# A change to a kernel

A Trainium2 kernel in raw Bass. Each change is traced through the code before it is run; then its result is given, and at the end why.

## The inputs

From the reference program:

~~~python
kernel_name = 'mk_recurrent_d1_jaxref_r4_5c5fb3'
~~~

The reference program's inputs, by name, type and shape:

~~~text
L0_attn_x: float32 [32, 512, 256]
L0_attn_x_proj_w: float32 [64, 256]
L0_attn_dt_proj_w: float32 [256, 32]
L0_attn_dt_proj_b: float32 [256]
L0_attn_A_log: float32 [256, 16]
L0_attn_D: float32 [256]
L0_attn_x_proj_b_w: float32 [64, 256]
L0_attn_dt_proj_b_w: float32 [256, 32]
L0_attn_dt_proj_b_b: float32 [256]
L0_attn_A_b_log: float32 [256, 16]
L0_attn_D_b: float32 [256]
L0_ffn_Wp1: float32 [256, 128]
L0_ffn_bp1: float32 [128]
L0_ffn_Wp2: float32 [128, 8]
L0_ffn_bp2: float32 [8]
L0_ffn_W1: float32 [8, 256, 512]
L0_ffn_b1: float32 [8, 512]
L0_ffn_W2: float32 [8, 512, 256]
L0_ffn_b2: float32 [8, 256]
L0_ffn_Wo: float32 [256, 256]
L0_ffn_bo: float32 [256]
~~~

## The kernel

This version passes the check below. Parts that the changes do not touch are left out, as marked.

~~~python
import concourse.bass as bass
from concourse import mybir
from contextlib import ExitStack
def mamba_moe_block(nc, x, xw_f, dtw_f, dtb_f, alog_f, d_f, xw_b, dtw_b, dtb_b, alog_b, d_b,
                    wp1, bp1, wp2, bp2, w1, b1, w2, b2, wo, bo,
                    w2o_dram, bias_dram, b_dram, out):
    f32, bf16, u32 = mybir.dt.float32, mybir.dt.bfloat16, mybir.dt.uint32
    f32r = mybir.dt.float32r
    ALU, ACT = mybir.AluOpType, mybir.ActivationFunctionType
    NB, T, D = x.shape
    P = 128
    DT = D // P
    C = T // P
    N = alog_f.shape[1]
    R = dtw_f.shape[1]
    NE, _, F = w1.shape
    FT = F // P
    STEPS = 2 * N
    UNITS = 13
    RING = 4
    DSLOTS = 2
    HSLOTS = 4
    GROUP = 2
    GROUPS = STEPS // GROUP
    GRING = 4
    MEAN, SCALE, SHIFT, NORM = 0, 1, 5, 6
    TRANS, XNT, PROJECT, HIGH, LOW = (7, 8), (8, 9), (9, 10), 11, 12
    EXPAND, ABS = (14, 15, 16, 17), (15, 16, 17, 18)
    EXP, SQUARE, QUAD, LN = (17, 30), (19, 33), (21, 34), (23, 32)
    POLY, LOG1P, STEPSIZE, DX = (26, 39), (25, 39), (26, 41), (30, 45)
    FFN_IN, HIDDEN, GELU = (18, 19, 20, 21, 22, 23, 24, 25), (20, 22, 24, 26), 27
    FFN_OUT, GATE = (28, 29, 30, 31, 33, 34, 35, 36), (33, 38)
    Y_OUT, Y_RESIDUAL = 1, 6
    EPS = 1e-5
    LN_SLACK = 7e-8
    SQ_SCALE, SQ_SHIFT, SQ_REST = 3 ** -0.5, -(3 ** 0.5) / 4, 13 / 16
    ctx = ExitStack()
    with ctx:
        def sb(name, shape, dt=f32):
            return ctx.enter_context(nc.sbuf_tensor(name, shape, dt))
        def pb2(name, shape):
            return ctx.enter_context(nc.psum_tensor(name, shape, f32))
        def sem(name):
            return ctx.enter_context(nc.semaphore(name))
        ident = sb("ident", [P, P])
        selector = sb("selector", [P, 2 * N], f32r)
        ones_row = sb("ones_row", [1, P])
        eps = sb("eps", [P, 1])
        sq_shift = sb("sq_shift", [P, 1])
        sq_rest = sb("sq_rest", [P, 1])
        xw_raw = sb("xw_raw", [P, D])
        dtw_raw = sb("dtw_raw", [P, 2, DT, P])
        wx = sb("wx", [P, DT, P])
# ... lines 54 to 105 left out
        low = sb("low", [P, T], f32r)
        dbc = sb("dbc", [P, 2, 2, T], f32r)
        ex = sb("ex", [P, 2, DT, T])
        poly = sb("poly", [P, 2, DT, T])
        lg = sb("lg", [P, 2, DT, T])
        delta = sb("delta", [P, 2, 2, DT, T])
        dx = sb("dx", [P, 2, 2, DT, T])
        w1_sb = sb("w1_sb", [P, DT, F])
# ... lines 114 to 119 left out
        projected = sb("projected", [P, T])
        b_sb = sb("b_sb", [P, GRING, GROUP, T])
        bx = sb("bx", [P, RING, DT, T])
        hs = sb("hs", [P, HSLOTS, DT, T])
        hc = sb("hc", [P, RING, DT, T])
# ... lines 125 to 138 left out
        s_ident0, s_ident, s_const, s_sel = (sem(n) for n in ("ident0", "ident_ready", "const_ready", "sel_ready"))
# ... lines 140 to 145 left out
        s_pf, s_hid = sem("front_unit_ready"), sem("hidden_copied")
        s_hi, s_lo = sem("high_done"), sem("low_done")
        s_abs, s_relu, s_ex, s_sq, s_lg = (sem(n) for n in ("abs_done", "relu_done", "ex_done", "square_done", "lg_done"))
        s_poly, s_min, s_delta, s_dx = (sem(n) for n in ("poly_done", "log1p_done", "delta_done", "dx_done"))
        s_gelu, s_zz, s_gate = (sem(n) for n in ("gelu_done", "zz_done", "gate_done"))
        s_dbc, s_quad = sem("dbc_moved"), sem("quadratic_done")
        s_sqr = sem("newton_operands")
        s_nwt, s_xnwt = sem("newton_steps"), sem("router_newton_steps")
        s_wo, s_dsum = sem("wo_loaded"), sem("skip_weights_summed")
# ... lines 155 to 157 left out
        s_proj, s_bstored = sem("projected_copied"), sem("b_stored")
        s_bsb, s_bx = [sem(f"b_loaded{i}") for i in range(GRING)], sem("bx_done")
        s_decay, s_scan, s_cps, s_hc, s_red = (sem(n) for n in ("decay_done", "scan_done", "c_psum", "hc_done", "sum_states_done"))
        s_edge, s_diag = sem("segment_edges"), sem("skip_diagonal")
        s_passed = sem("wait_passed")
        s_yg, s_out, s_store = sem("yg_done"), sem("out_done"), sem("stored")
        def wait(eng, s, value):
            if not isinstance(value, int) or value > 0:
                eng.wait_ge(s, value)
        def wait_alone(eng, s, value):
            if not isinstance(value, int) or value > 0:
                eng.wait_ge(s, value)
                eng.sem_inc(s_passed, 1)
        def rows(body):
            def run(eng):
                for par in range(2):
                    body(par, par, False)
                if NB > 4:
                    with eng.Fori(1, NB // 2 - 1) as i:
                        for par in range(2):
                            body(i * 2 + par, par, False)
                for par in range(2):
                    body(NB - 2 + par, par, par == 1)
            return run
# ... lines 182 to 187 left out
        def one(view, row):
            return view[row] if isinstance(row, int) else view[bass.ds(row, 1)].squeeze(0)
        block = ctx.enter_context(nc.Block())
        @block.sync
        def _(sp):
# ... lines 193 to 231 left out
            def load_expert(row):
                wait_alone(sp, s_pf, row * UNITS)
                wait_alone(sp, s_gelu, row)
                sel = sp.value_load(expert_row[0:1, row:row + 1] if isinstance(row, int) else expert_row[0:1, bass.ds(row, 1)],
                                    min_val=0, max_val=NE - 1)
                sp.dma_start(w1_sb[:, :, :], one(w1_v, sel)).then_inc(s_w, 16)
                sp.dma_start(w2o_sb[:, :, :], one(w2o_v, sel)).then_inc(s_w, 16)
                sp.dma_start(b1_sb[:, :], one(b1_v, sel), allow_slow_non_contiguous=True).then_inc(s_w, 16)
                sp.dma_start(bias3[:, :], one(bias_dram, sel)).then_inc(s_w, 16)
            def load_x(row):
                wait_alone(sp, s_xn, row * C)
                sp.dma_start(xin[:, :, :], one(x_rows, row)).then_inc(s_x, 16)
            def store(row):
                wait_alone(sp, s_out, row + 1)
                sp.dma_start(one(out_rows, row), og[:, :, :]).then_inc(s_store, 16)
            def load_residual(row):
                wait_alone(sp, s_out, row)
                sp.dma_start(xres[:, :, :], one(x_rows, row)).then_inc(s_xr, 16)
            def move_bc(row, par):
                wait_alone(sp, s_cps, (row - 1) * STEPS)
                wait_alone(sp, s_lo, row + 1)
                for g in range(2):
                    for a, part in enumerate((high, low)):
                        sp.dma_start(dbc[64 * a:64 * a + 64, par, g, :].bitcast(f32),
                                     part[64 * g:64 * g + 64, :].bitcast(f32)).then_inc(s_dbc, 16)
                wait_alone(sp, s_proj, row + 1)
                for g in range(2):
                    sp.dma_start(b_dram[par, g], projected[64 * g + R:64 * g + R + N, :]).then_inc(s_bstored, 16)
            def load_b(row, par, j):
                wait_alone(sp, s_bx, row * STEPS + (j - GRING + 1) * GROUP)
                if j == 0:
                    wait_alone(sp, s_bstored, row * 32 + 32)
                g, n = j * GROUP // N, j * GROUP % N
                sp.dma_start(b_sb[:, j % GRING, :, :].rearrange("p n t -> p (n t)"),
                             b_dram[par, g, n:n + GROUP, :].rearrange("(a n) t -> a (n t)", a=1).broadcast_to([P, GROUP * T])
                             ).then_inc(s_bsb[j % GRING], 16)
            load_expert(0)
            load_x(1)
            move_bc(0, 0)
            for j in range(GRING - 1):
                load_b(0, 0, j)
            def body(row, par, last):
                first, second_last = isinstance(row, int) and row == 0, isinstance(row, int) and row == NB - 2
                for i in range(GROUPS):
                    j = i + GRING - 1
                    if j < GROUPS:
                        load_b(row, par, j)
                    elif not last:
                        load_b(row + 1, 1 - par, j - GROUPS)
                    if i * GROUP == 8:
                        if not first:
                            store(row - 1)
                        load_residual(row)
                        if not last:
                            load_expert(row + 1)
                    if i * GROUP == 12 and not last:
                        if not second_last:
                            load_x(row + 2)
                        move_bc(row + 1, 1 - par)
# ... lines 291 to 294 left out
        def _(pool):
            nc.gpsimd.memset(ident[:, :], 0.0).then_inc(s_ident0, 1)
            nc.gpsimd.memset(ones_row[:, :], 1.0).then_inc(s_const, 1)
            nc.gpsimd.memset(eps[:, :], EPS).then_inc(s_const, 1)
            nc.gpsimd.memset(half_eps[:, :], -0.5 * EPS).then_inc(s_const, 1)
            nc.gpsimd.memset(sq_shift[:, :], SQ_SHIFT).then_inc(s_const, 1)
            nc.gpsimd.memset(sq_rest[:, :], SQ_REST).then_inc(s_const, 1)
            nc.gpsimd.memset(ones3[:, :], 1.0).then_inc(s_const, 1)
            nc.gpsimd.memset(dtw_raw[:, :, :, :], 0.0).then_inc(s_dtz, 1)
            pool.wait_ge(s_ident0, 1)
            nc.gpsimd.affine_select(out=ident[:, :], in_=ident[:, :], compare_op=ALU.not_equal, fill=1.0, base=0,
                                    pattern=[[-1, P]], channel_multiplier=1).then_inc(s_ident, 1)
            def step_x(row, par, g):
                pool.wait_ge(s_delta, row * 2 + g + 1)
                pool.wait_ge(s_xnT, row * 2 + 2)
                wait(pool, s_bx, (row - 1) * STEPS)
                nc.gpsimd.tensor_tensor(dx[:, par, g, :, :], delta[:, par, g, :, :], xnT[:, par, :, :], ALU.mult).then_inc(s_dx, 1)
            def polynomial(row, g):
                pool.wait_ge(s_quad, row * 2 + g + 1)
                nc.gpsimd.tensor_tensor(poly[:, g, :, :], poly[:, g, :, :], ex[:, g, :, :], ALU.mult).then_inc(s_poly, 1)
            def times_b(row, par, s):
                g = s // N
                if s % GROUP == 0:
                    j = s // GROUP
                    pool.wait_ge(s_bsb[j % GRING], (row * (GROUPS // GRING) + j // GRING) * 16 + 16)
                if s % N == 0:
                    pool.wait_ge(s_dx, row * 2 + g + 1)
                wait(pool, s_scan, row * STEPS + s - RING + 1)
                nc.gpsimd.tensor_tensor(bx[:, s % RING, :, :], dx[:, par, g, :, :],
                                        b_sb[:, s // GROUP % GRING, s % GROUP, :].unsqueeze(1).broadcast_to([P, DT, T]),
                                        ALU.mult).then_inc(s_bx, 1)
            def residual(row):
                pool.wait_ge(s_yg, row + 1)
                pool.wait_ge(s_xr, row * 16 + 16)
                nc.gpsimd.tensor_tensor(og[:, :, :], og[:, :, :], xres[:, :, :], ALU.add).then_inc(s_out, 1)
            def shift_of(row):
                wait_alone(pool, s_sqr, row * 3 + 3)
                wait(pool, s_xn, row * C)
                G = nc.gpsimd
                G.tensor_tensor(nwt[:, :], rsq[:, :], nvar[:, :], ALU.mult).then_inc(s_nwt, 1)
                wait_alone(pool, s_nwt, row * 3 + 1)
                G.tensor_scalar(nwt[:, :], nwt[:, :], 1.5, None, ALU.add).then_inc(s_nwt, 1)
                pool.wait_ge(s_nwt, row * 3 + 2)
                G.tensor_tensor(rs[:, :], nwt[:, :], rs[:, :], ALU.mult).then_inc(s_nwt, 1)
                pool.wait_ge(s_nwt, row * 3 + 3)
                G.tensor_tensor(shift[:, :], nmean[:, :], rs[:, :], ALU.mult).then_inc(s_shift, 1)
            def front(row, par, s):
                if s == SHIFT:
                    shift_of(row)
                if s in POLY:
                    polynomial(row, POLY.index(s))
                if s in DX:
                    step_x(row, par, DX.index(s))
            for s in range(STEPS):
                front(0, 0, s)
            def body(row, par, last):
                for s in range(STEPS):
                    times_b(row, par, s)
                    front(row, par, s + STEPS)
                    if not last:
                        front(row + 1, 1 - par, s)
                    if s == Y_RESIDUAL and not (isinstance(row, int) and row == 0):
                        residual(row - 1)
# ... lines 358 to 360 left out
        def _(act):
            A = nc.scalar.activation
            exp_ln = "natural_log_exp_and_others"
            act.preload_act_table_set(exp_ln)
            def normalise_scale(row):
                act.wait_ge(s_mv, row * C + C)
                wait(act, s_shift, row)
                A(lnv[:, :], mv[:, :, 1], ACT.Ln, bias=eps[:, :]).then_inc(s_ln, 1)
                A(nvar[:, :], mv[:, :, 1], ACT.Identity, scale=-0.5, bias=half_eps[:, :]).then_inc(s_sqr, 1)
                A(nmean[:, :], mv[:, :, 0], ACT.Identity, scale=-1.0).then_inc(s_sqr, 1)
                act.wait_ge(s_ln, row + 1)
                A(rs[:, :], lnv[:, :], ACT.Exp, scale=-0.5).then_inc(s_rs, 1)
                act.wait_ge(s_rs, row + 1)
                A(rsq[:, :], rs[:, :], ACT.Square).then_inc(s_sqr, 1)
            def normalise(row):
                act.wait_ge(s_shift, row + 1)
                wait(act, s_zz, row * 2)
                for c in range(C):
                    A(xn[:, c, :], xin[:, c, :], ACT.Identity, scale=rs[:, c:c + 1], bias=shift[:, c:c + 1]).then_inc(s_xn, 1)
            def copy_xnT(row, par, k):
                act.wait_ge(s_pf, row * UNITS + k + 1)
                if k == 0:
                    wait(act, s_red, (row - 2) * STEPS + 1)
                    wait(act, s_dx, (row - 1) * 2)
                A(xnT[:, par, k, :], fps[:, :], ACT.Copy).then_inc(s_xnT, 1)
            def high_part(row):
                act.wait_ge(s_pf, row * UNITS + 3)
                wait(act, s_dbc, row * 64)
                A(high[:, :], fps[:, :], ACT.Copy).then_inc(s_hi, 1)
                wait(act, s_bstored, row * 32)
                A(projected[:, :], fps[:, :], ACT.Copy).then_inc(s_proj, 1)
            def absolute(row, par, q):
                g, k = q // DT, q % DT
                act.wait_ge(s_pf, row * UNITS + 4 + q)
                wait(act, s_poly, (row - 1) * 2 + g + 1)
                bank = fps
                A(ex[:, g, k, :], bank[:, :], ACT.Abs, bias=dtb[:, g, k:k + 1]).then_inc(s_abs, 1)
                wait(act, s_dx, (row - 1) * 2)
                wait(act, s_decay, (row - 1) * 2 * STEPS)
                A(delta[:, par, g, k, :], bank[:, :], ACT.Relu, bias=dtb[:, g, k:k + 1]).then_inc(s_relu, 1)
            def exp_abs(row, g):
                act.wait_ge(s_abs, row * 4 + 2 * g + 2)
                A(ex[:, g, :, :], ex[:, g, :, :], ACT.Exp, scale=-1.0).then_inc(s_ex, 1)
            def log_one_plus(row, g):
                act.wait_ge(s_ex, row * 2 + g + 1)
                wait(act, s_delta, (row - 1) * 2 + g + 1)
                A(lg[:, g, :, :], ex[:, g, :, :], ACT.Ln, bias=1.0).then_inc(s_lg, 1)
            def square(row, g):
                act.wait_ge(s_ex, row * 2 + g + 1)
                wait(act, s_min, (row - 1) * 2 + g + 1)
                A(poly[:, g, :, :], ex[:, g, :, :], ACT.Square, scale=SQ_SCALE, bias=sq_shift[:, :]).then_inc(s_sq, 1)
            def quadratic(row, g):
                act.wait_ge(s_sq, row * 2 + g + 1)
                A(poly[:, g, :, :], poly[:, g, :, :], ACT.Identity, bias=sq_rest[:, :]).then_inc(s_quad, 1)
            def hidden(row, j):
                act.wait_ge(s_pf, row * UNITS + 8 + j)
                if j == 0:
                    act.wait_ge(s_w, row * 64 + 64)
                A(hT[:, j, :], fps[:, :], ACT.Identity, bias=b1_sb[:, j:j + 1]).then_inc(s_hid, 1)
            def gelu(row):
                act.wait_ge(s_hid, row * FT + FT)
                A(hT[:, :, :], hT[:, :, :], ACT.Gelu).then_inc(s_gelu, 1)
            def silu(row):
                act.wait_ge(s_zz, row * 2 + 2)
                wait(act, s_yg, row)
                A(gate[:, :, :], zz[:, :, :], ACT.Silu).then_inc(s_gate, 1)
            def front(row, par, s):
                if s == SCALE:
                    normalise_scale(row)
                if s == NORM:
                    normalise(row)
                if s in XNT:
                    copy_xnT(row, par, XNT.index(s))
                if s == HIGH:
                    high_part(row)
                if s in ABS:
                    absolute(row, par, ABS.index(s))
                if s in EXP:
                    exp_abs(row, EXP.index(s))
                if s in SQUARE:
                    square(row, SQUARE.index(s))
                if s in QUAD:
                    quadratic(row, QUAD.index(s))
                if s in LN:
                    log_one_plus(row, LN.index(s))
                if s in HIDDEN:
                    hidden(row, HIDDEN.index(s))
                if s == GELU:
                    gelu(row)
            def copy_w2o(pair):
                for a in range(2):
                    wait(act, s_w2st[a], pair * 16)
                    for h in range(2):
                        act.wait_ge(s_w2o, pair * 4 + 2 * a + h + 1)
                        A(w2o_st[a][:, 2 * h:2 * h + 2, :], w2o_ps[a][h][:, :].rearrange("p (j d) -> p j d", j=2),
                          ACT.Copy).then_inc(s_w2oc, 1)
            act.wait_ge(s_const, 6)
            for pair in range(NE // 2):
                copy_w2o(pair)
                if pair == 0:
                    act.wait_ge(s_rv, 2)
                    A(xl_ln[:, :], xl_mv[:, 1:2], ACT.Ln, bias=eps[0:NB, :]).then_inc(s_ra, 1)
                    act.wait_ge(s_ra, 1)
                    A(xl_rs[:, :], xl_ln[:, :], ACT.Exp, scale=-0.5).then_inc(s_ra, 1)
                    for s in range(SCALE + 1):
                        front(0, 0, s)
                if pair == 1:
                    act.wait_ge(s_rv, 3)
                    A(xnl[:, :], xl[:, :], ACT.Identity, scale=xl_rs[:, :], bias=xl_shift[:, :]).then_inc(s_ra, 1)
                    for s in range(SCALE + 1, NORM + 1):
                        front(0, 0, s)
# ... lines 472 to 485 left out
            def make_decay(row, par, s):
                g, n = s // N, s % N
                if n == 0:
                    act.wait_ge(s_delta, row * 2 + g + 1)
                wait(act, s_scan, row * STEPS + s - DSLOTS + 1)
                later, edge = (1, 0) if g == 0 else (0, T - 1)
                if n < DSLOTS:
                    A(dps[s % DSLOTS][:, later, edge:edge + 1], eps[:, :], ACT.Identity, scale=0.0).then_inc(s_edge, 1)
                for k in range(DT):
                    cols = slice(0, T) if k != later else slice(1, T) if g == 0 else slice(0, T - 1)
                    A(dps[s % DSLOTS][:, k, cols], delta[:, par, g, k, cols], ACT.Exp, scale=rate[:, g, k, n:n + 1]).then_inc(s_decay, 1)
            act.wait_ge(s_rate, 1)
            for s in range(DSLOTS):
                make_decay(0, 0, s)
            def body(row, par, last):
                for s in range(STEPS):
                    if s + DSLOTS < STEPS:
                        make_decay(row, par, s + DSLOTS)
                    elif not last:
                        make_decay(row + 1, 1 - par, s + DSLOTS - STEPS)
                    front(row, par, s + STEPS)
                    if not last:
                        front(row + 1, 1 - par, s)
                    if s == GELU:
                        silu(row)
                        act.preload_act_table_set(exp_ln)
            rows(body)(act)
        @block.vector
        def _(dve):
            V = nc.vector
            dve.wait_ge(s_ident, 1)
            V.tensor_tensor(selector[:, :], ident[:, R:64], ident[:, 64 + R:P], ALU.add).then_inc(s_sel, 1)
            def mean_variance(row):
                dve.wait_ge(s_x, row * 16 + 16)
                wait(dve, s_shift, row)
                for c in range(C):
                    V.bn_stats(stats[:, c, :], xin[:, c, :]).then_inc(s_bn, 1)
                wait_alone(dve, s_bn, row * C + C)
                for c in range(C):
                    V.bn_aggr(mv[:, c, :], stats[:, c, :]).then_inc(s_mv, 1)
            def low_part(row):
                dve.wait_ge(s_proj, row + 1)
                V.tensor_tensor(low[:, :], fps[:, :], high[:, :], ALU.subtract).then_inc(s_lo, 1)
            def log1p(row, g):
                dve.wait_ge(s_lg, row * 2 + g + 1)
                dve.wait_ge(s_poly, row * 2 + g + 1)
                V.scalar_tensor_tensor(lg[:, g, :, :], lg[:, g, :, :], LN_SLACK, poly[:, g, :, :],
                                       ALU.add, ALU.min).then_inc(s_min, 1)
            def step_size(row, par, g):
                dve.wait_ge(s_min, row * 2 + g + 1)
                dve.wait_ge(s_relu, row * 4 + 2 * g + 2)
                V.tensor_tensor(delta[:, par, g, :, :], lg[:, g, :, :], delta[:, par, g, :, :], ALU.add).then_inc(s_delta, 1)
            def gate_input(row, v):
                dve.wait_ge(s_pf, row * UNITS + 12 + v)
                if v == 0:
                    wait(dve, s_gate, row)
                V.scalar_tensor_tensor(zz[:, 2 * v:2 * v + 2, :], fps[:, :].rearrange("p (c d) -> p c d", c=2), 0.3,
                                       xn[:, 2 * v:2 * v + 2, :], ALU.mult, ALU.add).then_inc(s_zz, 1)
            def front(row, par, s):
                if s == MEAN:
                    mean_variance(row)
                if s == LOW:
                    low_part(row)
                if s in LOG1P:
                    log1p(row, LOG1P.index(s))
                if s in STEPSIZE:
                    step_size(row, par, STEPSIZE.index(s))
                if s in GATE:
                    gate_input(row, GATE.index(s))
            def output(row):
                dve.wait_ge(s_red, row * STEPS + STEPS)
                dve.wait_ge(s_gate, row + 1)
                wait(dve, s_store, row * 16)
                V.tensor_tensor(og[:, :, :], yps[:, :, :], gate[:, :, :], ALU.mult).then_inc(s_yg, 1)
            def times_c(row, s):
                dve.wait_ge(s_scan, row * STEPS + s + 1)
                dve.wait_ge(s_cps, row * STEPS + s + 1)
                wait(dve, s_red, row * STEPS + s - RING + 1)
                V.tensor_tensor(hc[:, s % RING, :, :], hs[:, s % HSLOTS, :, :],
                                cps[:, :].unsqueeze(1).broadcast_to([P, DT, T]), ALU.mult).then_inc(s_hc, 1)
            def scan(row, s):
                g, n = s // N, s % N
                u = slice(None) if g == 0 else slice(None, None, -1)
                dve.wait_ge(s_bx, row * STEPS + s + 1)
                if n < DSLOTS:
                    dve.wait_ge(s_edge, row * 2 * DSLOTS + g * DSLOTS + n + 1)
                dve.wait_ge(s_decay, row * DT * STEPS + DT * s + DT)
                wait(dve, s_hc, row * STEPS + s - HSLOTS + 1)
                V.tensor_tensor_scan(hs[:, s % HSLOTS, :, :].rearrange("p k t -> p (k t)")[:, u],
                                     dps[s % DSLOTS][:, :, :].rearrange("p k t -> p (k t)")[:, u],
                                     bx[:, s % RING, :, :].rearrange("p k t -> p (k t)")[:, u], 0.0,
                                     ALU.mult, ALU.add).then_inc(s_scan, 1)
            def copy_w2T(pair):
                for a in range(2):
                    for h in range(2):
                        dve.wait_ge(s_w2T, pair * 4 + 2 * a + h + 1)
                        V.tensor_copy(w2T_sb[:, h, :], w2T_ps[h]).then_inc(s_w2Tc, 1)
# ... lines 583 to 643 left out
            def body(row, par, last):
                for s in range(STEPS):
                    scan(row, s)
                    if s == Y_OUT and not (isinstance(row, int) and row == 0):
                        output(row - 1)
                    if s:
                        times_c(row, s - 1)
                    front(row, par, s + STEPS)
                    if not last:
                        front(row + 1, 1 - par, s)
                times_c(row, STEPS - 1)
# ... lines 655 to 657 left out
        def _(pe):
            M = nc.tensor.matmul
            def unit(row, u):
                if u == 0:
                    wait(pe, s_zz, row * 2)
                elif u < 3:
                    pe.wait_ge(s_xnT, row * 2 + u)
# ... lines 665 to 674 left out
            def transpose_xn(row, k):
                bank = unit(row, k)
                pe.wait_ge(s_xn, row * C + C)
                for c in range(C):
                    ins = nc.tensor.transpose(bank[:, c * P:(c + 1) * P], xn[:, c, k * P:(k + 1) * P], ident[:, :])
                ins.then_inc(s_pf, 1)
            def project(row, par, k):
                if k == 0:
                    unit(row, 2)
                    pe.wait_ge(s_xnT, row * 2 + 2)
                ins = M(fps[:, :], wx[:, k, :], xnT[:, par, k, :], start=(k == 0), stop=(k == DT - 1))
                if k == DT - 1:
                    ins.then_inc(s_pf, 1)
            def expand_delta(row, par, q):
                g, k = q // DT, q % DT
                bank = unit(row, 3 + q)
                if q == 0:
                    pe.wait_ge(s_dbc, row * 64 + 64)
                M(bank[:, :], dtw_high[:, g, k, :], dbc[:, par, g, :], start=True, stop=False)
                M(bank[:, :], dtw_low[:, g, k, :], dbc[:, par, g, :], start=False, stop=True).then_inc(s_pf, 1)
            def ffn_in(row, par, j, k):
                if k == 0:
                    unit(row, 7 + j)
                    pe.wait_ge(s_w, row * 64 + 64)
                ins = M(fps[:, :], w1_sb[:, k, j * P:(j + 1) * P], xnT[:, par, k, :], start=(k == 0), stop=(k == DT - 1))
                if k == DT - 1:
                    ins.then_inc(s_pf, 1)
            def ffn_out(row, part):
                v, h, half = part // 4, part // 2 % 2, part % 2
                c, to = 2 * v + h, fps[:, h * D:(h + 1) * D]
                if part % 4 == 0:
                    unit(row, 11 + v)
                    pe.wait_ge(s_gelu, row + 1)
                for j in range(half * 2, half * 2 + 2):
                    M(to, hT[:, j, c * P:(c + 1) * P], w2o_sb[:, j, :], start=(j == 0), stop=False)
                if half:
                    ins = M(to, ones3[:, :], bias3[:, :], start=False, stop=True)
                    if h:
                        ins.then_inc(s_pf, 1)
            def front(row, par, s):
                if s in TRANS:
                    transpose_xn(row, TRANS.index(s))
                if s in PROJECT:
                    project(row, par, PROJECT.index(s))
                if s in EXPAND:
                    expand_delta(row, par, EXPAND.index(s))
                if s in FFN_IN:
                    i = FFN_IN.index(s)
                    ffn_in(row, par, i // 2, i % 2)
                if s in FFN_OUT:
                    ffn_out(row, FFN_OUT.index(s))
            def broadcast_c(row, par, s):
                wait(pe, s_hc, row * STEPS + s)
                g, n = s // N, s % N
                M(cps[:, :], selector[:, N + n:N + n + 1].broadcast_to([P, P]), dbc[:, par, g, :], start=True, stop=True).then_inc(s_cps, 1)
            def skip_term(row, par):
                wait(pe, s_yg, row)
                for c in range(C):
                    for k in range(DT):
                        M(yps[:, c, k * P:(k + 1) * P], xnT[:, par, k, c * P:(c + 1) * P], dskip_diag[:, k, :],
                          start=(c % 2 == 0 and k == 0), stop=False, skip_group_check=True)
            def add_state(row, s):
                pe.wait_ge(s_hc, row * STEPS + s + 1)
                for c in range(C):
                    for k in range(DT):
                        ins = M(yps[:, c, k * P:(k + 1) * P], hc[:, s % RING, k, c * P:(c + 1) * P], ident[:, :],
                                start=False, stop=(s == STEPS - 1), is_transpose=True, skip_group_check=True)
                ins.then_inc(s_red, 1)
            def product(pair):
                for a in range(2):
                    pe.wait_ge(s_w2[a], pair * 16 + 16)
                    for h in range(2):
                        for j in range(2):
                            for k in range(DT):
                                ins = nc.tensor.transpose(w2T_ps[h][:, (j * DT + k) * P:(j * DT + k + 1) * P],
                                                          w2_in[a][:, 2 * h + j, k * P:(k + 1) * P], ident[:, :])
                        ins.then_inc(s_w2T, 1)
                    for h in range(2):
                        pe.wait_ge(s_w2Tc, pair * 4 + 2 * a + h + 1)
                        wait(pe, s_w2oc, pair * 4 + 2 * a + h - 3)
                        for j in range(2):
                            for k in range(DT):
                                ins = M(w2o_ps[a][h][:, j * D:(j + 1) * D], w2T[:, 2 * h + j, k, :], wo_sb[:, k, :],
                                        start=(k == 0), stop=(k == DT - 1))
                        ins.then_inc(s_w2o, 1)
            pe.wait_ge(s_ident, 1)
            pe.wait_ge(s_wo, 16)
            for pair in range(NE // 2):
                product(pair)
                if pair == 0:
                    pe.wait_ge(s_b2T, 32)
                    pe.wait_ge(s_const, 6)
                    pe.wait_ge(s_wload, 13 * 16)
                    for k in range(DT):
                        M(bias_ps[0:NE, 0:D], b2T[:, k, :], wo_sb[:, k, :], start=(k == 0), stop=False)
                    M(bias_ps[0:NE, 0:D], ones_row[:, 0:NE], bo_row[:, :], start=False, stop=True).then_inc(s_bias, 1)
                if pair == 2:
                    pe.wait_ge(s_ra, 3)
# ... lines 773 to 791 left out
            M(router_ps[0:NB, 384:384 + NE], hA[:, :], wp2_sb[:, :], start=True, stop=False)
            M(router_ps[0:NB, 384:384 + NE], ones_row[:, 0:NB], bp2_row[:, :], start=False, stop=True).then_inc(s_rp, 1)
            pe.wait_ge(s_sel, 1)
            pe.wait_ge(s_wev, 3)
# ... lines 796 to 801 left out
            pe.wait_ge(s_diag, DT)
            def body(row, par, last):
                for s in range(STEPS):
                    if s + 1 < STEPS:
                        broadcast_c(row, par, s + 1)
                    elif not last:
                        broadcast_c(row + 1, 1 - par, 0)
                    if s == 0:
                        skip_term(row, par)
                    front(row, par, s + STEPS)
                    if not last:
                        front(row + 1, 1 - par, s)
                    add_state(row, s)
            rows(body)(pe)
_INS = ["L0_attn_x", "L0_attn_x_proj_w", "L0_attn_dt_proj_w", "L0_attn_dt_proj_b", "L0_attn_A_log", "L0_attn_D",
        "L0_attn_x_proj_b_w", "L0_attn_dt_proj_b_w", "L0_attn_dt_proj_b_b", "L0_attn_A_b_log", "L0_attn_D_b",
        "L0_ffn_Wp1", "L0_ffn_bp1", "L0_ffn_Wp2", "L0_ffn_bp2", "L0_ffn_W1", "L0_ffn_b1", "L0_ffn_W2", "L0_ffn_b2",
        "L0_ffn_Wo", "L0_ffn_bo"]
def kernel(**inputs):
# ... lines 821 to 825 left out
    for name in _INS:
        a = _np.ascontiguousarray(inputs[name])
        arrays[f"in_{name}_dram"] = a
        args.append(nc.dram_tensor(f"in_{name}_dram", a.shape, mybir.dt.from_np(a.dtype), kind="ExternalInput").ap())
    ne, f, d = inputs["L0_ffn_W2"].shape
    w2o = nc.dram_tensor("w2o_scratch", (ne, f, d), mybir.dt.float32, kind="Internal").ap()
    bias = nc.dram_tensor("bias_scratch", (ne, 3, d), mybir.dt.bfloat16, kind="Internal").ap()
    b = nc.dram_tensor("b_scratch", (2, 2, inputs["L0_attn_A_log"].shape[1], inputs["L0_attn_x"].shape[1]), mybir.dt.float32, kind="Internal").ap()
    out = nc.dram_tensor("out_0_dram", inputs["L0_attn_x"].shape, mybir.dt.float32, kind="ExternalOutput").ap()
    mamba_moe_block(nc, *args, w2o, bias, b, out)
    r = _run(nc, [arrays], core_ids=[0])
    return r.results[0]["out_0_dram"]
~~~

## The check

Each version is built for the chip and then run in the instruction-level simulator with its race detector on. The run must end, and the outputs must be finite and agree with the reference within bounds. A version can fail by a data race, a semaphore race, a deadlock, NaN or inf, wrong values, a read of memory that it has not written, or a refusal by the build. The simulator fills memory that was never written with NaN and refuses most reads of bytes that still belong to an earlier tile.

## Change 1, to the kernel above

~~~diff
--- before.py
+++ after.py
@@ -26,14 +26,19 @@
     MEAN, SCALE, SHIFT, NORM = 0, 1, 5, 6
     TRANS, XNT, PROJECT, HIGH, LOW = (7, 8), (8, 9), (9, 10), 11, 12
     EXPAND, ABS = (14, 15, 16, 17), (15, 16, 17, 18)
-    EXP, SQUARE, QUAD, LN = (17, 30), (19, 33), (21, 34), (23, 32)
-    POLY, LOG1P, STEPSIZE, DX = (26, 39), (25, 39), (26, 41), (30, 45)
+    EXP, LN, SQUARE, RATIO = (17, 30), (18, 31), (19, 32), (20, 33)
+    LOG1P, STEPSIZE, DX = (23, 37), (26, 41), (29, 44)
     FFN_IN, HIDDEN, GELU = (18, 19, 20, 21, 22, 23, 24, 25), (20, 22, 24, 26), 27
     FFN_OUT, GATE = (28, 29, 30, 31, 33, 34, 35, 36), (33, 38)
-    Y_OUT, Y_RESIDUAL = 1, 6
+    SILU, Y_OUT, Y_RESIDUAL = 13, 1, 5
+    POOL_C, C_LAG, ADD_LAG = (3, 9, 15, 21, 27), 3, 2
+    ON_DVE = [s for s in range(STEPS) if s not in POOL_C]
+    ND, NPC = len(ON_DVE), len(POOL_C)
+    ADDED = [s for i in range(STEPS + ADD_LAG) for s in ((i,) if i in ON_DVE else ()) + ((i - ADD_LAG,) if i - ADD_LAG in POOL_C else ())]
     EPS = 1e-5
-    LN_SLACK = 7e-8
-    SQ_SCALE, SQ_SHIFT, SQ_REST = 3 ** -0.5, -(3 ** 0.5) / 4, 13 / 16
+    LN_SCALE, LN_SHIFT = 0.6110144853591919, 0.6499999761581421
+    SQ_SCALE, SQ_SHIFT = 0.19103506207466125, -1.1882922649383545
+    RATIO_SCALE, RATIO_SHIFT = -0.547777533531189, -0.11567272990942001
     ctx = ExitStack()
     with ctx:
         def sb(name, shape, dt=f32):
@@ -46,8 +51,9 @@
         selector = sb("selector", [P, 2 * N], f32r)
         ones_row = sb("ones_row", [1, P])
         eps = sb("eps", [P, 1])
+        ln_shift = sb("ln_shift", [P, 1])
         sq_shift = sb("sq_shift", [P, 1])
-        sq_rest = sb("sq_rest", [P, 1])
+        ratio_shift = sb("ratio_shift", [P, 1])
         xw_raw = sb("xw_raw", [P, D])
         dtw_raw = sb("dtw_raw", [P, 2, DT, P])
         wx = sb("wx", [P, DT, P])
@@ -106,8 +112,8 @@
         low = sb("low", [P, T], f32r)
         dbc = sb("dbc", [P, 2, 2, T], f32r)
         ex = sb("ex", [P, 2, DT, T])
-        poly = sb("poly", [P, 2, DT, T])
-        lg = sb("lg", [P, 2, DT, T])
+        lg = sb("lg", [P, DT, T])
+        c_sb = sb("c_sb", [P, NPC, T])
         delta = sb("delta", [P, 2, 2, DT, T])
         dx = sb("dx", [P, 2, 2, DT, T])
         w1_sb = sb("w1_sb", [P, DT, F])
@@ -146,9 +152,9 @@
         s_pf, s_hid = sem("front_unit_ready"), sem("hidden_copied")
         s_hi, s_lo = sem("high_done"), sem("low_done")
         s_abs, s_relu, s_ex, s_sq, s_lg = (sem(n) for n in ("abs_done", "relu_done", "ex_done", "square_done", "lg_done"))
-        s_poly, s_min, s_delta, s_dx = (sem(n) for n in ("poly_done", "log1p_done", "delta_done", "dx_done"))
+        s_log1p, s_delta, s_dx = (sem(n) for n in ("log1p_done", "delta_done", "dx_done"))
         s_gelu, s_zz, s_gate = (sem(n) for n in ("gelu_done", "zz_done", "gate_done"))
-        s_dbc, s_quad = sem("dbc_moved"), sem("quadratic_done")
+        s_dbc, s_ratio = sem("dbc_moved"), sem("ratio_done")
         s_sqr = sem("newton_operands")
         s_nwt, s_xnwt = sem("newton_steps"), sem("router_newton_steps")
         s_wo, s_dsum = sem("wo_loaded"), sem("skip_weights_summed")
@@ -159,6 +165,7 @@
         s_bsb, s_bx = [sem(f"b_loaded{i}") for i in range(GRING)], sem("bx_done")
         s_decay, s_scan, s_cps, s_hc, s_red = (sem(n) for n in ("decay_done", "scan_done", "c_psum", "hc_done", "sum_states_done"))
         s_edge, s_diag = sem("segment_edges"), sem("skip_diagonal")
+        s_csb, s_hcp = sem("c_loaded"), sem("hc_pool_done")
         s_passed = sem("wait_passed")
         s_yg, s_out, s_store = sem("yg_done"), sem("out_done"), sem("stored")
         def wait(eng, s, value):
@@ -168,6 +175,14 @@
             if not isinstance(value, int) or value > 0:
                 eng.wait_ge(s, value)
                 eng.sem_inc(s_passed, 1)
+        def on_dve(s):
+            return sum(1 for v in ON_DVE if v < s)
+        def on_pool(s):
+            return sum(1 for v in POOL_C if v < s)
+        def added_through(row, s):
+            if s < 0:
+                row, s = row - 1, s + STEPS
+            return row * STEPS + ADDED.index(s) + 1
         def rows(body):
             def run(eng):
                 for par in range(2):
@@ -248,7 +263,7 @@
                 wait_alone(sp, s_out, row)
                 sp.dma_start(xres[:, :, :], one(x_rows, row)).then_inc(s_xr, 16)
             def move_bc(row, par):
-                wait_alone(sp, s_cps, (row - 1) * STEPS)
+                wait_alone(sp, s_cps, (row - 1) * ND)
                 wait_alone(sp, s_lo, row + 1)
                 for g in range(2):
                     for a, part in enumerate((high, low)):
@@ -256,7 +271,7 @@
                                      part[64 * g:64 * g + 64, :].bitcast(f32)).then_inc(s_dbc, 16)
                 wait_alone(sp, s_proj, row + 1)
                 for g in range(2):
-                    sp.dma_start(b_dram[par, g], projected[64 * g + R:64 * g + R + N, :]).then_inc(s_bstored, 16)
+                    sp.dma_start(b_dram[par, g], projected[64 * g + R:64 * g + 64, :]).then_inc(s_bstored, 16)
             def load_b(row, par, j):
                 wait_alone(sp, s_bx, row * STEPS + (j - GRING + 1) * GROUP)
                 if j == 0:
@@ -265,6 +280,10 @@
                 sp.dma_start(b_sb[:, j % GRING, :, :].rearrange("p n t -> p (n t)"),
                              b_dram[par, g, n:n + GROUP, :].rearrange("(a n) t -> a (n t)", a=1).broadcast_to([P, GROUP * T])
                              ).then_inc(s_bsb[j % GRING], 16)
+            def load_c(row, par, i):
+                wait_alone(sp, s_hcp, (row - 1) * NPC + i + 1)
+                g, n = POOL_C[i] // N, POOL_C[i] % N
+                sp.dma_start(c_sb[:, i, :], b_dram[par, g, N + n:N + n + 1, :].broadcast_to([P, T])).then_inc(s_csb, 16)
             load_expert(0)
             load_x(1)
             move_bc(0, 0)
@@ -278,6 +297,9 @@
                         load_b(row, par, j)
                     elif not last:
                         load_b(row + 1, 1 - par, j - GROUPS)
+                    for s in range(i * GROUP, i * GROUP + GROUP):
+                        if s in POOL_C:
+                            load_c(row, par, POOL_C.index(s))
                     if i * GROUP == 8:
                         if not first:
                             store(row - 1)
@@ -298,7 +320,8 @@
             nc.gpsimd.memset(eps[:, :], EPS).then_inc(s_const, 1)
             nc.gpsimd.memset(half_eps[:, :], -0.5 * EPS).then_inc(s_const, 1)
             nc.gpsimd.memset(sq_shift[:, :], SQ_SHIFT).then_inc(s_const, 1)
-            nc.gpsimd.memset(sq_rest[:, :], SQ_REST).then_inc(s_const, 1)
+            nc.gpsimd.memset(ratio_shift[:, :], RATIO_SHIFT).then_inc(s_const, 1)
+            nc.gpsimd.memset(ln_shift[:, :], LN_SHIFT).then_inc(s_const, 1)
             nc.gpsimd.memset(ones3[:, :], 1.0).then_inc(s_const, 1)
             nc.gpsimd.memset(dtw_raw[:, :, :, :], 0.0).then_inc(s_dtz, 1)
             pool.wait_ge(s_ident0, 1)
@@ -309,9 +332,19 @@
                 pool.wait_ge(s_xnT, row * 2 + 2)
                 wait(pool, s_bx, (row - 1) * STEPS)
                 nc.gpsimd.tensor_tensor(dx[:, par, g, :, :], delta[:, par, g, :, :], xnT[:, par, :, :], ALU.mult).then_inc(s_dx, 1)
-            def polynomial(row, g):
-                pool.wait_ge(s_quad, row * 2 + g + 1)
-                nc.gpsimd.tensor_tensor(poly[:, g, :, :], poly[:, g, :, :], ex[:, g, :, :], ALU.mult).then_inc(s_poly, 1)
+            def log1p(row, g):
+                pool.wait_ge(s_ratio, row * 2 + g + 1)
+                nc.gpsimd.tensor_tensor(lg[:, :, :], lg[:, :, :], ex[:, g, :, :], ALU.mult).then_inc(s_log1p, 1)
+            def step_size(row, par, g):
+                pool.wait_ge(s_log1p, row * 2 + g + 1)
+                pool.wait_ge(s_relu, row * 4 + 2 * g + 2)
+                nc.gpsimd.tensor_tensor(delta[:, par, g, :, :], lg[:, :, :], delta[:, par, g, :, :], ALU.add).then_inc(s_delta, 1)
+            def times_c(row, s):
+                pool.wait_ge(s_scan, row * STEPS + s + 1)
+                pool.wait_ge(s_csb, (row * NPC + on_pool(s)) * 16 + 16)
+                wait(pool, s_red, added_through(row, s - RING))
+                nc.gpsimd.tensor_tensor(hc[:, s % RING, :, :], hs[:, s % HSLOTS, :, :],
+                                        c_sb[:, on_pool(s), :].unsqueeze(1).broadcast_to([P, DT, T]), ALU.mult).then_inc(s_hcp, 1)
             def times_b(row, par, s):
                 g = s // N
                 if s % GROUP == 0:
@@ -341,8 +374,10 @@
             def front(row, par, s):
                 if s == SHIFT:
                     shift_of(row)
-                if s in POLY:
-                    polynomial(row, POLY.index(s))
+                if s in LOG1P:
+                    log1p(row, LOG1P.index(s))
+                if s in STEPSIZE:
+                    step_size(row, par, STEPSIZE.index(s))
                 if s in DX:
                     step_x(row, par, DX.index(s))
             for s in range(STEPS):
@@ -350,6 +385,8 @@
             def body(row, par, last):
                 for s in range(STEPS):
                     times_b(row, par, s)
+                    if s - C_LAG in POOL_C:
+                        times_c(row, s - C_LAG)
                     front(row, par, s + STEPS)
                     if not last:
                         front(row + 1, 1 - par, s)
@@ -392,7 +429,7 @@
             def absolute(row, par, q):
                 g, k = q // DT, q % DT
                 act.wait_ge(s_pf, row * UNITS + 4 + q)
-                wait(act, s_poly, (row - 1) * 2 + g + 1)
+                wait(act, s_log1p, (row - 1) * 2 + g + 1)
                 bank = fps
                 A(ex[:, g, k, :], bank[:, :], ACT.Abs, bias=dtb[:, g, k:k + 1]).then_inc(s_abs, 1)
                 wait(act, s_dx, (row - 1) * 2)
@@ -403,15 +440,14 @@
                 A(ex[:, g, :, :], ex[:, g, :, :], ACT.Exp, scale=-1.0).then_inc(s_ex, 1)
             def log_one_plus(row, g):
                 act.wait_ge(s_ex, row * 2 + g + 1)
-                wait(act, s_delta, (row - 1) * 2 + g + 1)
-                A(lg[:, g, :, :], ex[:, g, :, :], ACT.Ln, bias=1.0).then_inc(s_lg, 1)
+                wait(act, s_delta, row * 2 + g)
+                A(lg[:, :, :], ex[:, g, :, :], ACT.Ln, scale=LN_SCALE, bias=ln_shift[:, :]).then_inc(s_lg, 1)
             def square(row, g):
-                act.wait_ge(s_ex, row * 2 + g + 1)
-                wait(act, s_min, (row - 1) * 2 + g + 1)
-                A(poly[:, g, :, :], ex[:, g, :, :], ACT.Square, scale=SQ_SCALE, bias=sq_shift[:, :]).then_inc(s_sq, 1)
-            def quadratic(row, g):
+                act.wait_ge(s_lg, row * 2 + g + 1)
+                A(lg[:, :, :], lg[:, :, :], ACT.Square, scale=SQ_SCALE, bias=sq_shift[:, :]).then_inc(s_sq, 1)
+            def ratio(row, g):
                 act.wait_ge(s_sq, row * 2 + g + 1)
-                A(poly[:, g, :, :], poly[:, g, :, :], ACT.Identity, bias=sq_rest[:, :]).then_inc(s_quad, 1)
+                A(lg[:, :, :], lg[:, :, :], ACT.Square, scale=RATIO_SCALE, bias=ratio_shift[:, :]).then_inc(s_ratio, 1)
             def hidden(row, j):
                 act.wait_ge(s_pf, row * UNITS + 8 + j)
                 if j == 0:
@@ -439,8 +475,8 @@
                     exp_abs(row, EXP.index(s))
                 if s in SQUARE:
                     square(row, SQUARE.index(s))
-                if s in QUAD:
-                    quadratic(row, QUAD.index(s))
+                if s in RATIO:
+                    ratio(row, RATIO.index(s))
                 if s in LN:
                     log_one_plus(row, LN.index(s))
                 if s in HIDDEN:
@@ -454,7 +490,7 @@
                         act.wait_ge(s_w2o, pair * 4 + 2 * a + h + 1)
                         A(w2o_st[a][:, 2 * h:2 * h + 2, :], w2o_ps[a][h][:, :].rearrange("p (j d) -> p j d", j=2),
                           ACT.Copy).then_inc(s_w2oc, 1)
-            act.wait_ge(s_const, 6)
+            act.wait_ge(s_const, 7)
             for pair in range(NE // 2):
                 copy_w2o(pair)
                 if pair == 0:
@@ -506,7 +542,9 @@
                     front(row, par, s + STEPS)
                     if not last:
                         front(row + 1, 1 - par, s)
-                    if s == GELU:
+                    if s == GELU and not last:
+                        act.preload_act_table_set(exp_ln)
+                    if s == SILU:
                         silu(row)
                         act.preload_act_table_set(exp_ln)
             rows(body)(act)
@@ -526,15 +564,6 @@
             def low_part(row):
                 dve.wait_ge(s_proj, row + 1)
                 V.tensor_tensor(low[:, :], fps[:, :], high[:, :], ALU.subtract).then_inc(s_lo, 1)
-            def log1p(row, g):
-                dve.wait_ge(s_lg, row * 2 + g + 1)
-                dve.wait_ge(s_poly, row * 2 + g + 1)
-                V.scalar_tensor_tensor(lg[:, g, :, :], lg[:, g, :, :], LN_SLACK, poly[:, g, :, :],
-                                       ALU.add, ALU.min).then_inc(s_min, 1)
-            def step_size(row, par, g):
-                dve.wait_ge(s_min, row * 2 + g + 1)
-                dve.wait_ge(s_relu, row * 4 + 2 * g + 2)
-                V.tensor_tensor(delta[:, par, g, :, :], lg[:, g, :, :], delta[:, par, g, :, :], ALU.add).then_inc(s_delta, 1)
             def gate_input(row, v):
                 dve.wait_ge(s_pf, row * UNITS + 12 + v)
                 if v == 0:
@@ -546,10 +575,6 @@
                     mean_variance(row)
                 if s == LOW:
                     low_part(row)
-                if s in LOG1P:
-                    log1p(row, LOG1P.index(s))
-                if s in STEPSIZE:
-                    step_size(row, par, STEPSIZE.index(s))
                 if s in GATE:
                     gate_input(row, GATE.index(s))
             def output(row):
@@ -559,8 +584,8 @@
                 V.tensor_tensor(og[:, :, :], yps[:, :, :], gate[:, :, :], ALU.mult).then_inc(s_yg, 1)
             def times_c(row, s):
                 dve.wait_ge(s_scan, row * STEPS + s + 1)
-                dve.wait_ge(s_cps, row * STEPS + s + 1)
-                wait(dve, s_red, row * STEPS + s - RING + 1)
+                dve.wait_ge(s_cps, row * ND + on_dve(s) + 1)
+                wait(dve, s_red, added_through(row, s - RING))
                 V.tensor_tensor(hc[:, s % RING, :, :], hs[:, s % HSLOTS, :, :],
                                 cps[:, :].unsqueeze(1).broadcast_to([P, DT, T]), ALU.mult).then_inc(s_hc, 1)
             def scan(row, s):
@@ -570,7 +595,11 @@
                 if n < DSLOTS:
                     dve.wait_ge(s_edge, row * 2 * DSLOTS + g * DSLOTS + n + 1)
                 dve.wait_ge(s_decay, row * DT * STEPS + DT * s + DT)
-                wait(dve, s_hc, row * STEPS + s - HSLOTS + 1)
+                used = s - HSLOTS
+                if used % STEPS in POOL_C:
+                    wait(dve, s_hcp, (row if used >= 0 else row - 1) * NPC + on_pool(used % STEPS) + 1)
+                else:
+                    wait(dve, s_hc, (row if used >= 0 else row - 1) * ND + on_dve(used % STEPS) + 1)
                 V.tensor_tensor_scan(hs[:, s % HSLOTS, :, :].rearrange("p k t -> p (k t)")[:, u],
                                      dps[s % DSLOTS][:, :, :].rearrange("p k t -> p (k t)")[:, u],
                                      bx[:, s % RING, :, :].rearrange("p k t -> p (k t)")[:, u], 0.0,
@@ -646,7 +675,7 @@
                     scan(row, s)
                     if s == Y_OUT and not (isinstance(row, int) and row == 0):
                         output(row - 1)
-                    if s:
+                    if s and s - 1 in ON_DVE:
                         times_c(row, s - 1)
                     front(row, par, s + STEPS)
                     if not last:
@@ -724,7 +753,7 @@
                 if s in FFN_OUT:
                     ffn_out(row, FFN_OUT.index(s))
             def broadcast_c(row, par, s):
-                wait(pe, s_hc, row * STEPS + s)
+                wait(pe, s_hc, row * ND + on_dve(s))
                 g, n = s // N, s % N
                 M(cps[:, :], selector[:, N + n:N + n + 1].broadcast_to([P, P]), dbc[:, par, g, :], start=True, stop=True).then_inc(s_cps, 1)
             def skip_term(row, par):
@@ -734,11 +763,14 @@
                         M(yps[:, c, k * P:(k + 1) * P], xnT[:, par, k, c * P:(c + 1) * P], dskip_diag[:, k, :],
                           start=(c % 2 == 0 and k == 0), stop=False, skip_group_check=True)
             def add_state(row, s):
-                pe.wait_ge(s_hc, row * STEPS + s + 1)
+                if s in POOL_C:
+                    pe.wait_ge(s_hcp, row * NPC + on_pool(s) + 1)
+                else:
+                    pe.wait_ge(s_hc, row * ND + on_dve(s) + 1)
                 for c in range(C):
                     for k in range(DT):
                         ins = M(yps[:, c, k * P:(k + 1) * P], hc[:, s % RING, k, c * P:(c + 1) * P], ident[:, :],
-                                start=False, stop=(s == STEPS - 1), is_transpose=True, skip_group_check=True)
+                                start=False, stop=(s == ADDED[-1]), is_transpose=True, skip_group_check=True)
                 ins.then_inc(s_red, 1)
             def product(pair):
                 for a in range(2):
@@ -763,7 +795,7 @@
                 product(pair)
                 if pair == 0:
                     pe.wait_ge(s_b2T, 32)
-                    pe.wait_ge(s_const, 6)
+                    pe.wait_ge(s_const, 7)
                     pe.wait_ge(s_wload, 13 * 16)
                     for k in range(DT):
                         M(bias_ps[0:NE, 0:D], b2T[:, k, :], wo_sb[:, k, :], start=(k == 0), stop=False)
@@ -802,16 +834,19 @@
             pe.wait_ge(s_diag, DT)
             def body(row, par, last):
                 for s in range(STEPS):
-                    if s + 1 < STEPS:
+                    if s + 1 in ON_DVE:
                         broadcast_c(row, par, s + 1)
-                    elif not last:
+                    elif s + 1 == STEPS and not last:
                         broadcast_c(row + 1, 1 - par, 0)
                     if s == 0:
                         skip_term(row, par)
                     front(row, par, s + STEPS)
                     if not last:
                         front(row + 1, 1 - par, s)
-                    add_state(row, s)
+                    if s in ON_DVE:
+                        add_state(row, s)
+                    if s - ADD_LAG in POOL_C:
+                        add_state(row, s - ADD_LAG)
             rows(body)(pe)
 _INS = ["L0_attn_x", "L0_attn_x_proj_w", "L0_attn_dt_proj_w", "L0_attn_dt_proj_b", "L0_attn_A_log", "L0_attn_D",
         "L0_attn_x_proj_b_w", "L0_attn_dt_proj_b_w", "L0_attn_dt_proj_b_b", "L0_attn_A_b_log", "L0_attn_D_b",
@@ -830,7 +865,7 @@
     ne, f, d = inputs["L0_ffn_W2"].shape
     w2o = nc.dram_tensor("w2o_scratch", (ne, f, d), mybir.dt.float32, kind="Internal").ap()
     bias = nc.dram_tensor("bias_scratch", (ne, 3, d), mybir.dt.bfloat16, kind="Internal").ap()
-    b = nc.dram_tensor("b_scratch", (2, 2, inputs["L0_attn_A_log"].shape[1], inputs["L0_attn_x"].shape[1]), mybir.dt.float32, kind="Internal").ap()
+    b = nc.dram_tensor("b_scratch", (2, 2, 2 * inputs["L0_attn_A_log"].shape[1], inputs["L0_attn_x"].shape[1]), mybir.dt.float32, kind="Internal").ap()
     out = nc.dram_tensor("out_0_dram", inputs["L0_attn_x"].shape, mybir.dt.float32, kind="ExternalOutput").ap()
     mamba_moe_block(nc, *args, w2o, bias, b, out)
     r = _run(nc, [arrays], core_ids=[0])
~~~

### Trace

1. Hunks in order.
- Schedule constants: `POLY` and `QUAD` go, `RATIO` and `SILU` arrive. `POOL_C`, `ON_DVE`, `ADDED` and new fit constants arrive.
- SBUF: `ln_shift` and `ratio_shift` added, `sq_rest` and `poly` removed, `lg` loses its g dimension, `c_sb` added.
- Semaphores: `s_log1p`, `s_ratio`, `s_csb`, `s_hcp`; helpers `on_dve`, `on_pool`, `added_through`.
- SP: `s_cps` count in `ND`, wider `b_dram` store, new `load_c`.
- Pool: one more memset, and `log1p`, `step_size`, `times_c`.
- ACT: `log_one_plus`, `square`, `ratio`; `silu` moves to step 13; constant wait becomes 7.
- DVE: softplus removed, `times_c` only for `ON_DVE`, `scan` waits on two counters.
- PE: broadcasts skip `POOL_C`, `add_state` is reordered. `b_scratch` doubles its rows.

2. Shapes. `selector` is [P, 2N] and is filled from `ident[:, R:64]`, so R+2N=64. The steps fit N=16, R=32, STEPS=32. The store `projected[64*g+R:64*g+64]` has 32 rows and `b_dram` now has 2N=32. `load_b` reads rows 0..15 and `load_c` reads N+n, the C rows. With T=512, `poly` frees 8 KiB, `lg` frees 4 KiB and `c_sb` takes 10 KiB. Space shrinks.

3. Does the new fit give log(1+e)? At e=0: ln 0.65=-0.4308, first square (-1.2706)²=1.6144, then (-0.8843-0.1157)²=1.000. At e=0.5 the factor is 0.8109, product 0.4055, which is ln 1.5. At e=1: ln 1.261=0.2319, square 1.3087, then (-0.8326)²=0.6932. The numbers agree.

4. Constants: `ones_row`, `eps`, `half_eps`, `sq_shift`, `ratio_shift`, `ln_shift`, `ones3` make 7 increments; both printed waits ask 7. Any further wait on `s_const` lies in lines left out.

5. One `lg` for both g. For g=0: Ln at 18, Square 19, Square 20, Pool multiply 23, Pool add 26. For g=1, Ln at 31 has `wait(act, s_delta, row * 2 + g)`, so the g=0 add has finished reading. Row+1 waits for (row+1)*2, both adds. Within ACT, `s_lg` and `s_sq` order the in-place passes; Pool waits on `s_ratio` and then `s_log1p`. `ex` is rewritten only after `s_log1p` of the same g one row earlier. All operands are SBUF, so Pool may take them.

6. Can ACT and Pool block each other here? ACT at 31 needs Pool step 26, which needs `s_ratio` from ACT 20 and `s_scan` at most 23, fed by decays issued by ACT iteration 21. Decay 16, issued at ACT iteration 14, needs the second delta: Pool front 41, its iteration 9, whose `s_ratio` comes from ACT iteration 1. These resolve.

7. ACT tables. `gelu` at 27 is followed by a preload for every non-last row; `silu` at 13 waits on zz from DVE iterations 1 and 6, then preloads again before Exp at 17. The prologue's Gelu lies in lines left out.

8. `ADDED` starts 0,1,2,4,5,3,6,7,8,10,11,9 and ends 28,29,27,30,31. PE at s adds s, then s-2, the same order. `times_c(7)` on DVE waits `added_through(3)`=row*32+6, after state 3 left hc slot 3. Pool step 3 waits for state 31 of the previous row, row*32. Pool step 9 waits for state 5, count row*32+5. Both writers of `hc` are guarded.

9. `hs`: `scan(7)` has used=3 and waits `s_hcp` row*5+1; `scan(4)` waits `s_hc` row*27+1; `scan(31)` has used=27 and waits row*5+5. At s=0, used%32=28 takes the previous row's DVE count, row*27-3+0: `on_dve(28)`=23, so (row-1)*27+24. Correct.

10. `cps`: broadcast 4 is issued at PE s=3 after `s_hc` row*27+3, states 0,1,2. Its reader waits `s_cps` row*27+4. Row+1's first waits (row+1)*27, met by DVE's final `times_c(31)`. `move_bc` waits (row-1)*27, all broadcasts of the row that last used that parity.

11. Cycle around Pool's lag: PE at s=5 adds 3 and needs Pool iteration 6, which needs scans through 3, c slot 0 (SP group 1) and old additions. At s=29 PE has already issued broadcast 30 before waiting for state 27, and Pool iteration 30 needs scan 27. No cycle is found. SP stopped at group 4 for `store(row - 1)` needs Pool iteration 5, while b through step 15 and c slot 1 are already issued.

12. `load_c` buffers: `c_sb[:, i]` waits `s_hcp` (row-1)*5+i+1, its reader one row earlier. The `b_dram` rows are stored before `load_b` j=0 passes `s_bstored`, ahead of all `load_c` of that row.

13. `load_c` completion. Five loads share `s_csb`, and Pool waits `(row * NPC + on_pool(s)) * 16 + 16`. The Trainium skill's DMA page says completion is not FIFO per issuing engine, and that two DMAs in flight on one semaphore can fill each other's counts. Is each load ordered after the wait for the one before? Loads sit at groups 1, 4, 7, 10, 13.
- Group 4: `load_b` j=7 first waits `s_bx` row*32+8; `times_b(7)` follows Pool's `times_c(3)` at iteration 6. Ordered.
- Group 7: bx 14, `times_b(13)` after `times_c(9)` at 12. Ordered.
- Group 10: bx 20, `times_b(19)` after `times_c(15)` at 18. Ordered.
- Group 13, not last: j=16 becomes `load_b(row+1, .., 0)`, wait (row+1)*32-6=row*32+26; `times_b(25)` follows `times_c(21)` at 24. Ordered.
- Next row's group 1: bx (row+1)*32+2 follows `times_c(27)`. Ordered.

14. Last row, group 13: `elif not last` is false, so no `load_b` and no `s_bx` wait. SP's newest wait is at group 12, j=15: row*32+24, met by `times_b(23)`. Pool's `times_c(21)` runs at iteration 24, after that. `load_c(.., 4)` itself waits only `s_hcp` (row-1)*5+5, the previous row. Group 12's block is `i * GROUP == 12`, that is i=6, so it adds nothing here. Nothing orders the fifth load's increments after Pool's wait for (row*5+3)*16+16.

15. Consequence: loads 3 and 4 may be in flight together, and Pool's wait for load 3 can be met partly by load 4's engines. Then `c_sb[:, 3]` may be read before it lands. `load_b` avoids this by one semaphore per slot; `s_csb` has one for all. In practice load 3 has several steps of lead, so values would probably be right; a detector that follows orderings still sees the ambiguous wait.

16. Weighing. The fit, rings, counts and progress hold. The one open ordering is `s_csb` in the last row between the loads for steps 21 and 27, where the group-13 `load_b` wait vanishes. The forecast is a semaphore race. The doubt is whether the detector treats increments of one queue as ordered.

Verdict before the run: it fails with a semaphore race (chance of passing: 36 in 100).

### Result

The version failed with a semaphore race.

~~~text
SemaphoreRace: Pool (I-2012) waits for semaphore $173 c_loaded >= 2544, which can be met by SP (I-908) (incremented it to 2544) and also by SP (I-917) (incremented it to 2560): on hardware the wait may pass after either.
~~~

## Trying a fix

Step 14 found this. In the message, 2544 = 159*16 is Pool's wait for the step-21 load (I-908), and 2560 = 160*16 comes from the step-27 load (I-917). The repair must put each load after Pool's use of the preceding one.

~~~diff
--- before.py
+++ after.py
@@ -282,5 +282,5 @@
                              ).then_inc(s_bsb[j % GRING], 16)
             def load_c(row, par, i):
-                wait_alone(sp, s_hcp, (row - 1) * NPC + i + 1)
+                wait_alone(sp, s_hcp, row * NPC + i)
                 g, n = POOL_C[i] // N, POOL_C[i] % N
                 sp.dma_start(c_sb[:, i, :], b_dram[par, g, N + n:N + n + 1, :].broadcast_to([P, T])).then_inc(s_csb, 16)
~~~

Load i now waits until all row*NPC+i earlier Pool products are done, so its increments follow Pool's wait for the preceding load. The count exceeds the old one by four, so slot reuse stays guarded. The risk is a deadlock: the last load needs Pool iteration 24, whose b loads end at j=12, issued at group 9. Other loads already had this ordering through s_bx. A later value fault remains possible, but passing is likely. Chance of passing: 89 in 100.

The patched version passed the check.

The run confirms the cause and the forecast: with the wait `row * NPC + i` the message is gone and nothing further fails; the patched version was not run on a chip. The patch cures the fault. That the repair must put each load after Pool's use of the preceding one was too strict: on the shared semaphore it is enough that the load's increments are ordered after Pool's wait for the preceding load, or after that load's own increments. It gives up the overlap, in the last row, of the fifth C load with Pool's step-21 product. A semaphore per slot, like `s_bsb`, would be another place to mend and would keep that overlap.

## Why change 1 failed

The deciding rule is that, where a consumer waits one by one for DMA loads of 16 each on one semaphore, an increment which a wait does not count is safe only when it is ordered after that wait or after the increments that the wait counts. The DMA page of the Trainium skill supports it: a later DMA's engines can fill an earlier one's count. So a chip could read `c_sb[:, 3]` partly stale; how often was not measured. Before the change there were no C loads, and `load_b` had a semaphore per slot.

The trace in hindsight. The forecast of a semaphore race was right. Step 14 decided it, with step 13's ordered groups as contrast. The result settles step 16's doubt: increments from one SP queue are not treated as ordered. Step 15's "values would probably be right" is a guess, not run. Steps 4 and 7 left any further `s_const` wait and the prologue's Gelu to unseen lines; the patched version's pass shows only that the simulator met no trouble there.

To carry over. When new DMA loads into several slots share one counting semaphore and the consumer waits for them one by one, check for each pair of successive loads that the later one's increments are ordered after the consumer's wait for the earlier, or after all the increments of the earlier; or give each slot its own semaphore and check its successive loads in the same way. Check the last row apart, where a skipped prefetch can take away the wait that ordered them.
